# A change to a kernel

A Trainium2 kernel in Tile for eight cores. Each change is traced through the code before it is run; then its result is given, and at the end why.

## The inputs

From the reference program:

~~~python
kernel_name = 'mk_vit_tower_cls_d1_tok_img1024_r4_543267'
~~~

The reference program's inputs, by name, type and shape, before any split over the cores:

~~~text
x: bfloat16 [32, 3, 96, 96]
cls_tok: bfloat16 [1, 1, 256]
L0_tok_cls_token: bfloat16 [1, 1, 256]
L0_tok_cls_pos_embedding: bfloat16 [1, 1, 256]
L0_tok_ln1_g: bfloat16 [768]
L0_tok_ln1_b: bfloat16 [768]
L0_tok_W: bfloat16 [768, 256]
L0_tok_bias: bfloat16 [256]
L0_tok_ln2_g: bfloat16 [256]
L0_tok_ln2_b: bfloat16 [256]
L0_attn_W: bfloat16 [768, 256]
L0_attn_b: bfloat16 [768]
L0_ffn_centroids: bfloat16 [8, 256]
L0_ffn_ln_g: bfloat16 [8, 256]
L0_ffn_ln_b: bfloat16 [8, 256]
L0_ffn_w1: bfloat16 [8, 1024, 256]
L0_ffn_b1: bfloat16 [8, 1024]
L0_ffn_w2: bfloat16 [8, 256, 1024]
L0_ffn_b2: bfloat16 [8, 256]
~~~

## The kernel

This version passes the check below.

~~~python
import numpy as np
import ml_dtypes
from concourse import mybir
import concourse.bass as bass
BF = mybir.dt.bfloat16
F32 = mybir.dt.float32
FR = mybir.dt.float32r
F16 = mybir.dt.float16
OP = mybir.AluOpType
ACTF = mybir.ActivationFunctionType
AX = mybir.AxisListType
G8 = [list(range(8))]
CORES = ("core_a", "core_b", "hbm")
EPS = 1e-5
CAP = 48
NB = CAP // 16
T = 38
def input_shard_spec():
    return {
        "x": (CORES, None, None, None),
        "L0_ffn_ln_g": (CORES, None),
        "L0_ffn_ln_b": (CORES, None),
        "L0_ffn_w1": (CORES, None, None),
        "L0_ffn_b1": (CORES, None),
        "L0_ffn_w2": (CORES, None, None),
    }
def _consts():
    pos = np.arange(36)
    hy, wx = pos // 6, pos % 6
    omega = (1.0 / np.float32(10000.0) ** (np.arange(64, dtype=np.float32) / np.float32(63))).astype(np.float32)
    xx = wx[:, None].astype(np.float32) * omega[None]
    yy = hy[:, None].astype(np.float32) * omega[None]
    pe36 = np.concatenate([np.sin(xx), np.cos(xx), np.sin(yy), np.cos(yy)], 1)
    pe = np.zeros((128, 256), np.float32)
    t_of = np.arange(128) % 64
    i_of = np.arange(128) // 64
    valid = t_of < T
    for i in range(2):
        pe[64 * i + 2:64 * i + 38] = pe36
    nd = np.zeros((2, 128), np.float32)
    for b in range(2):
        nd[b] = valid & ((t_of >= 2) | ((b == 0) & (i_of == 0)))
    dup = lambda b, p: t_of[p] < 2 and not (b == 0 and i_of[p] == 0)
    L = np.zeros((3, 128, 128), np.float32)
    for li, (bs, bd) in enumerate(((0, 0), (0, 1), (1, 1))):
        for p in range(128):
            if not valid[p]:
                continue
            if dup(bd, p):
                if t_of[p] == 1 and bs == 0:
                    L[li, 0, p] = 1.0
                continue
            for q in range(128):
                if nd[bs, q] and (bs < bd or q < p):
                    L[li, q, p] = 1.0
    mask = np.zeros((128, T), np.float32)
    maskt = np.zeros((128, T), np.float32)
    delta = np.zeros((128, T), np.float32)
    s_of = np.arange(T)
    for p in range(128):
        t = t_of[p]
        if t < T:
            mask[p] = np.where(s_of > t, -1e30, 0.0)
            maskt[p] = np.where(t > s_of, -1e30, 0.0)
            delta[p, t] = 1.0
    bones = (i_of[:, None] == i_of[None, :]).astype(np.float32)
    ind = np.zeros((128, 384), np.float32)
    patch = (t_of >= 2) & valid
    ind[0, 128:256] = patch
    ind[1, 256:384] = patch
    ind[2, 256:384] = t_of == 0
    ind[3, 256:384] = t_of == 1
    ind[4, 256:384] = t_of == 1
    pe_hi = pe.astype(ml_dtypes.bfloat16).astype(np.float32)
    pe_lo = pe - pe_hi
    row0 = np.zeros((128, 256), np.float32)
    row0[0, 0:128] = 1.0
    row0[0, 128:256] = ~valid
    e256 = np.tile(256.0 * np.arange(8), (128, 1))
    cb = np.concatenate([ind, pe_hi, pe_lo, row0, mask, maskt, delta, bones, L[0], L[1], L[2], nd[0][:, None], nd[1][:, None], e256], 1)
    kmask = np.zeros((128, 4), np.float32)
    for p in range(128):
        kmask[p, (p % 64) // 16] = 1.0
    cf = np.concatenate([kmask, (nd.T - 1.0) * 1e4, np.tile(np.arange(8.0), (128, 1)), np.eye(128)], 1)
    io = np.tile((256 * np.arange(8)[:, None] + np.arange(CAP)[None]).reshape(-1), (128, 1))
    return cb.astype(ml_dtypes.bfloat16), cf.astype(np.float32), io.astype(np.float16)
def kernel(tc, ins, outs):
    nc = tc.nc
    ET = mybir.EngineType
    with tc.sbuf_pool(name="sb", bufs=1) as pool, tc.psum_pool(name="ps", bufs=8) as pp:
        with tc.manual_schedule(engines={ET.PE, ET.DVE, ET.Activation}):
            _body(tc, nc, ins, outs, pool, pp)
def _body(tc, nc, ins, outs, pool, pp):
    ins = {k: v[(slice(None),) * len(v.shape)] for k, v in ins.items()}
    out = outs[0][:, :, :]
    cb_np, cf_np, io_np = _consts()
    cb_d = nc.inline_tensor(cb_np, name="cbf")
    cf_d = nc.inline_tensor(cf_np, name="cf32")
    io_d = nc.inline_tensor(io_np, name="cio")
    V, S, P, PE, Y = nc.vector, nc.scalar, nc.gpsimd, nc.tensor, nc.sync
    R2 = range(2)
    def sb(shape, dt, name):
        return pool.tile(shape, dt, name=name)
    def ps1(shape, dt, name):
        return pp.tile(shape, dt, name=name, tag="g")
    xt = sb([72, 16, 96], BF, "xt")
    xw = sb([72, 6, 16, 16], BF, "xw")
    idb = sb([128, 128], BF, "idb")
    W = sb([128, 2, 3, 256], BF, "W")
    NCB = cb_np.shape[1]
    cb = sb([128, NCB], BF, "cb")
    cf = sb([128, cf_np.shape[1]], F32, "cf")
    io = sb([128, 8 * CAP], F16, "io")
    wq = sb([128, 6, 256], BF, "wq")
    w1 = sb([128, 8, 256], BF, "w1")
    w2 = sb([128, 2, 1024], BF, "w2")
    gb1 = sb([128, 2, 2, 3], BF, "gb1")
    vec = sb([5, 256], BF, "vec")
    b2t = sb([8, 256], BF, "b2t")
    tbias = sb([1, 256], BF, "tbias")
    rows = sb([128, 768], BF, "rows")
    cen = sb([8, 256], BF, "cen")
    fgb = sb([128, 2, 2], BF, "fgb")
    fb1 = sb([128, 8], BF, "fb1")
    zb = sb([128, 512], BF, "zb")
    onesr = sb([128, 128], FR, "onesr")
    xT = sb([128, 6, 4, 64], FR, "xT")
    xsq = sb([128, 6, 4, 64], FR, "xsq")
    gW = sb([128, 6, 258], FR, "gW")
    V.memset(zb[:], 0.0)
    P.memset(idb[:], 0.0)
    P.affine_select(out=idb[:], in_=idb[:], compare_op=OP.not_equal, fill=1.0, base=0, pattern=[[-1, 128]], channel_multiplier=1)
    V.memset(rows[:], 0.0)
    Y.dma_start(out=xt[:], in_=ins["x"].rearrange("b c (h p) w -> (b c h) p w", p=16))
    S.dma_start(out=gb1[:, 0], in_=ins["L0_tok_ln1_g"].rearrange("(a q c) -> q a c", a=2, c=3))
    Y.dma_start(out=W[:], in_=ins["L0_tok_W"].rearrange("(a q c) d -> q a c d", a=2, c=3))
    S.dma_start(out=gb1[:, 1], in_=ins["L0_tok_ln1_b"].rearrange("(a q c) -> q a c", a=2, c=3))
    S.dma_start(out=tbias[:], in_=ins["L0_tok_bias"].unsqueeze(0))
    S.preload_act_table_set("natural_log_exp_and_others")
    Y.dma_start(out=cb[:], in_=cb_d[:, :])
    for j, (nm_, ap) in enumerate((("L0_tok_ln2_g", None), ("L0_tok_ln2_b", None), ("cls_tok", 0), ("L0_tok_cls_token", 0), ("L0_tok_cls_pos_embedding", 0))):
        P.dma_start(out=vec[j:j + 1], in_=ins[nm_].unsqueeze(0) if ap is None else ins[nm_][0])
    Y.dma_start(out=wq[:], in_=ins["L0_attn_W"].rearrange("(n p) c -> p n c", p=128))
    Y.dma_start(out=rows[0:1, 0:768], in_=ins["L0_attn_b"].unsqueeze(0))
    Y.dma_start(out=cf[:], in_=cf_d[:, :])
    Y.dma_start(out=fgb[:, 0, :], in_=ins["L0_ffn_ln_g"][0].rearrange("(n p) -> p n", p=128))
    Y.dma_start(out=fgb[:, 1, :], in_=ins["L0_ffn_ln_b"][0].rearrange("(n p) -> p n", p=128))
    Y.dma_start(out=w1[:], in_=ins["L0_ffn_w1"][0].rearrange("(n p) d -> p n d", p=128))
    Y.dma_start(out=cen[:], in_=ins["L0_ffn_centroids"])
    Y.dma_start(out=w2[:], in_=ins["L0_ffn_w2"][0].rearrange("(n p) f -> p n f", p=128))
    Y.dma_start(out=io[:], in_=io_d[:, :])
    Y.dma_start(out=fb1[:], in_=ins["L0_ffn_b1"][0].rearrange("(n p) -> p n", p=128))
    Y.dma_start(out=b2t[:], in_=ins["L0_ffn_b2"])
    o = 0
    def cut(n):
        nonlocal o
        o += n
        return cb[:, o - n:o]
    ind = cut(384)[0:5]
    peh, pel = cut(256), cut(256)
    e0 = cut(128)
    inv0 = cut(128)
    mask, maskt, delta = cut(T), cut(T), cut(T)
    bones = cut(128)
    Lm = [cut(128) for _ in range(3)]
    ndc = [cut(1), cut(1)]
    e256 = cut(8)
    kmask = cf[:, 0:4]
    ndb = cf[:, 4:6]
    e8 = cf[:, 6:14]
    idf = cf[:, 14:142]
    xTp = xT[:].rearrange("p c b t -> p (c b) t")
    xsp = xsq[:].rearrange("p c b t -> p (c b) t")
    V.memset(xTp[:, :, 0:2].bitcast(F32), 0.0)
    V.memset(xTp[:, :, 38:64].bitcast(F32), 0.0)
    V.memset(xsp[:, :, 0:2].bitcast(F32), 0.0)
    V.memset(xsp[:, :, 38:64].bitcast(F32), 0.0)
    V.memset(onesr[:].bitcast(F32), 1.0)
    V.memset(gW[:, :, 256:258].bitcast(F32), 1.0)
    epst = sb([128, 2], F32, "epst")
    onesb = sb([1, 128], BF, "onesb")
    V.memset(onesb[:], 1.0)
    V.memset(epst[:, 0:1], EPS)
    V.memset(epst[:, 1:2], EPS * EPS)
    Vt = [sb([128, 16, 17], BF, f"Vt{b}") for b in R2]
    pat = sb([128, 16, 17], BF, "pat")
    P.memset(pat[:], 0.0)
    P.memset(pat[0:1, :, 16:17], 1.0)
    for b in R2:
        P.memset(Vt[b][:, :, 16:17], 1.0)
    wi = [0]
    def warm(n, on=None, w=128):
        src = zb[:, 0:w] if on is None else on
        d = ps1([128, src.shape[1]], F32, f"warm{wi[0]}")
        wi[0] += 1
        for _ in range(n):
            PE.matmul(d[:], lhsT=zb[:, 0:128], rhs=src, start=True, stop=True)
    def bits(t):
        return t[:].bitcast(BF).rearrange("p (n two) -> p n two", two=2)[:, :, 1]
    warm(26)
    xps = [ps1([128, 3, 4, 36], F32, f"xps{a}") for a in range(2)]
    xtv = xt[:].rearrange("q p (w z) -> q w p z", w=6)
    V.tensor_copy(xw[:, 0:3], xtv[:, 0:3])
    V.tensor_copy(xw[:, 3:6], xtv[:, 3:6])
    g1f = sb([128, 6], F32, "g1f")
    S.copy(g1f[:], gb1[:, 0].rearrange("p a c -> p (a c)"))
    Wv = W[:].rearrange("p a c d -> p (a c) d")
    b1f = gb1[:, 1].rearrange("p a c -> p (a c)")
    for a in range(2):
        for w in range(6):
            PE.matmul(xps[a][:, :, :, w::6].rearrange("p c b h -> p b c h"), lhsT=xw[:, w, a * 8:a * 8 + 8].rearrange("q p z -> q (p z)"),
                      rhs=idb[0:72, 0:72], start=True, stop=True)
        if a == 0:
            warm(2)
    ccp = ps1([128, 256], F32, "ccp")
    def pe_cc(ks):
        for k in ks:
            PE.matmul(ccp[:], lhsT=b1f[:, k:k + 1].broadcast_to([128, 128]), rhs=Wv[:, k], start=(k == 0), stop=False)
    pe_cc((0, 1))
    def gwv(k):
        V.tensor_scalar(gW[:, k, 0:256], Wv[:, k], g1f[:, k:k + 1], None, OP.mult)
    def gws(k):
        S.activation(gW[:, k, 0:256], Wv[:, k], ACTF.Copy, scale=g1f[:, k:k + 1])
    def xte(k):
        V.tensor_copy(xT[:, 3 * k:3 * k + 3, :, 2:38], xps[k][:])
    def xse(k):
        S.activation(xsq[:, 3 * k:3 * k + 3, :, 2:38], xps[k][:], ACTF.Square)
    P.tensor_scalar(gW[:, 2, 0:256], Wv[:, 2], g1f[:, 2:3], None, OP.mult)
    gwv(0), gwv(1), xte(0), xte(1)
    gws(3), gws(4), gws(5)
    cbs = sb([128, 256], F32, "cbs")
    xse(0)
    xse(1)
    def rsq(dst, var, eps=None, scale=1.0, bias=0.0):
        S.activation(dst, var, ACTF.Ln, bias=epst[:, 0:1] if eps is None else eps, scale=scale)
        S.activation(dst, dst, ACTF.Exp, scale=-0.5, bias=bias)
    def each(shape, dt, name):
        return [sb(shape, dt, f"{name}{b}") for b in R2]
    F = [128, 256]
    C1 = [128, 1]
    nm, msq, var, r1, r2, ra = (each(C1, F32, n) for n in ("nm", "msq", "var", "r1", "r2", "ra"))
    epm = each(C1, F32, "epm")
    u, z, wg, h, att, h1 = (each(F, F32, n) for n in ("u", "z", "wg", "h", "att", "hh"))
    st = [[sb([128, 6], F32, f"st{s}{b}") for b in R2] for s in range(3)]
    mv = [[sb([128, 2], F32, f"mv{s}{b}") for b in R2] for s in range(2)]
    xs0 = each(F, BF, "xs0")
    xsT = each([128, 2, 128], BF, "xsT")
    q = each([128, 2, 128], BF, "q")
    k_ = each([128, 2, 128], BF, "k")
    km = each([128, 4, 2, 128], BF, "km")
    WT = sb([128, 2, 768], BF, "WT")
    wps = {}
    def pe_wt(c):
        wps[c] = ps1([128, 768], BF, f"wps{c}")
        for n in range(6):
            PE.transpose(wps[c][:, n * 128:(n + 1) * 128], wq[:, n, c * 128:(c + 1) * 128], idb[:])
    yps, xp, qp, kp, vp = {}, {}, {}, {}, {}
    qps = {}
    def xTb(t, k, b):
        return t[:, k, 2 * b:2 * b + 2].rearrange("p i t -> p (i t)")
    def pe_y(b):
        yps[b] = ps1([128, 258], F32, f"yps{b}")
        for k in range(6):
            PE.matmul(yps[b][:], lhsT=xTb(xT, k, b), rhs=gW[:, k], start=(k == 0), stop=(k == 5))
    def pe_q(b):
        qps[b] = ps1([128, 128], F32, f"qps{b}")
        for k in range(6):
            PE.matmul(qps[b][:], lhsT=xTb(xsq, k, b), rhs=onesr[:], start=(k == 0), stop=(k == 5))
    csp = ps1([128, 256], F32, "csp")
    csb = sb([128, 256], F32, "csb")
    for j, k in enumerate((0, 3, 1, 4, 2, 5)):
        PE.matmul(csp[:], lhsT=onesr[:], rhs=gW[:, k, 0:256], start=(j == 0), stop=(j == 5))
    S.activation(csb[:], csp[:], ACTF.Copy, scale=-1.0 / 768)
    pe_y(0)
    pe_q(0)
    pe_cc((2, 3, 4, 5))
    PE.matmul(ccp[:], lhsT=onesb[:], rhs=tbias[:], start=False, stop=True)
    gbp = ps1([128, 2, 256], F32, "gbp")
    PE.matmul(gbp[:, 0], lhsT=ind[:, 128:256], rhs=vec[:], start=True, stop=True)
    PE.matmul(gbp[:, 1], lhsT=ind[:, 256:384], rhs=vec[:], start=True, stop=False)
    PE.matmul(gbp[:, 1], lhsT=idb[:], rhs=peh, start=False, stop=False)
    PE.matmul(gbp[:, 1], lhsT=idb[:], rhs=pel, start=False, stop=True)
    pe_y(1)
    pe_q(1)
    mrp = ps1([1, 128], F32, "mrp")
    for k in range(6):
        PE.matmul(mrp[:], lhsT=onesr[:, 0:1], rhs=xTb(xT, k, 1), start=(k == 0), stop=(k == 5))
    csr = sb([1, 256], FR, "csr")
    mrs = sb([1, 128], FR, "mrs")
    pe_wt(0)
    drep = sb([128, T, 8], BF, "drep")
    P.tensor_copy(drep[:], delta.unsqueeze(2).broadcast_to([128, T, 8]))
    fgf = sb([128, 2], F32, "fgf")
    P.tensor_copy(fgf[:], fgb[:, 0])
    fb1f = sb([128, 8], F32, "fb1f")
    cenm = sb([8, 1], F32, "cenm")
    cens = sb([8, 256], F32, "cens")
    cenc = sb([8, 256], F32, "cenc")
    w1u = sb([128, 2, 1024], BF, "w1u")
    w1T = sb([128, 2, 1024], BF, "w1T")
    w2T = sb([128, 8, 256], BF, "w2T")
    wp1, wp2 = {}, {}
    def pe_w1(c):
        wp1[c] = ps1([128, 1024], BF, f"w1p{c}")
        for n in range(8):
            PE.transpose(wp1[c][:, n * 128:(n + 1) * 128], w1[:, n, c * 128:(c + 1) * 128], idb[:])
    def pe_w2(hh):
        wp2[hh] = ps1([128, 4, 256], BF, f"w2p{hh}")
        for n in range(4):
            for c in range(2):
                PE.transpose(wp2[hh][:, n, c * 128:(c + 1) * 128], w2[:, c, (hh * 4 + n) * 128:(hh * 4 + n + 1) * 128], idb[:])
    def s_msq(b):
        S.activation(msq[b][:], yps[b][:, 256:257], ACTF.Square, scale=1.0 / 768)
    def v_nm(b):
        V.tensor_copy(nm[b][:], yps[b][:, 256:257])
    def v_var(b):
        V.tensor_scalar(epm[b][:], msq[b][:], -1.0, EPS, OP.mult, OP.add)
        V.scalar_tensor_tensor(var[b][:], qps[b][:, 0:1], 1.0 / 768, msq[b][:], OP.mult, OP.max)
    def v_u(b):
        V.scalar_tensor_tensor(u[b][:], csb[:], nm[b][:], yps[b][:, 0:256], OP.mult, OP.add)
    def r_ln1(b):
        rsq(r1[b][:], var[b][:], eps=epm[b][:])
    def v_z(b):
        V.scalar_tensor_tensor(z[b][:], u[0][:] if b == 0 else yps[1][:, 0:256], r1[b][:], cbs[:], OP.mult, OP.add)
    def v_bs(s, b, t):
        V.bn_stats(st[s][b][:], t)
    def v_ba(s, b):
        V.bn_aggr(mv[s][b][:], st[s][b][:])
    def v_w(b):
        V.scalar_tensor_tensor(wg[b][:], z[b][:], mv[0][b][:, 0:1], GB[:, 0], OP.subtract, OP.mult)
    def v_h(b):
        V.scalar_tensor_tensor(h[b][:], wg[b][:], r2[b][:], GB[:, 1], OP.mult, OP.add)
    def v_xs0(b):
        V.tensor_scalar(xs0[b][:], h[b][:], mv[1][b][:, 0:1], ra[b][:], OP.subtract, OP.mult)
    def pe_xp(b):
        xp[b] = ps1([128, 2, 128], BF, f"xp{b}")
        for c in range(2):
            PE.transpose(xp[b][:, c], xs0[b][:, c * 128:(c + 1) * 128], idb[:])
    def ev_w1(eng, c, lo, hi):
        (V.tensor_copy if eng is V else S.copy)(w1u[:, c, lo:hi], wp1[c][:, lo:hi])
    def sc_w1(c):
        P.tensor_scalar(w1T[:, c], w1u[:, c], fgf[:, c:c + 1], None, OP.mult)
    GB = sb([128, 2, 256], F32, "GB")
    s_msq(0)
    v_nm(0)
    v_var(0)
    r_ln1(0)
    S.copy(cbs[:], ccp[:])
    v_u(0)
    S.copy(GB[:], gbp[:])
    S.activation(csr[:], csp[0:1, :], ACTF.Copy, scale=-1.0 / 768)
    v_z(0)
    v_bs(0, 0, z[0][:])
    s_msq(1)
    S.copy(mrs[:], mrp[:])
    PE.matmul(yps[1][:, 0:256], lhsT=mrs[:], rhs=csr[:], start=False, stop=True, skip_group_check=True)
    pe_wt(1)
    pe_w1(0)
    pe_w1(1)
    v_ba(0, 0)
    rsq(r2[0][:], mv[0][0][:, 1:2])
    v_w(0)
    warm(2, bits(wg[0]))
    v_var(1)
    r_ln1(1)
    v_h(0)
    S.copy(WT[:, 0], wps[0][:])
    S.copy(WT[:, 1], wps[1][:])
    v_z(1)
    warm(2, bits(z[1]))
    v_bs(1, 0, h[0][:])
    warm(2, bits(h[0]))
    v_bs(0, 1, z[1][:])
    v_ba(1, 0)
    rsq(ra[0][:], mv[1][0][:, 1:2])
    v_ba(0, 1)
    rsq(r2[1][:], mv[0][1][:, 1:2])
    v_w(1)
    warm(2, bits(wg[1]))
    v_xs0(0)
    pe_xp(0)
    v_h(1)
    S.copy(xsT[0][:], xp[0][:])
    v_bs(1, 1, h[1][:])
    v_ba(1, 1)
    rsq(ra[1][:], mv[1][1][:, 1:2])
    v_xs0(1)
    def pe_qk(b):
        kp[b] = ps1([128, 2, 128], F32, f"kp{b}")
        qp[b] = ps1([128, 2, 128], F32, f"qp{b}")
        for n in (2, 3, 0, 1):
            dst = (qp if n < 2 else kp)[b][:, n % 2]
            PE.matmul(dst, lhsT=rows[:, n * 128:(n + 1) * 128], rhs=e0, start=True, stop=False)
            for c in range(2):
                PE.matmul(dst, lhsT=WT[:, c, n * 128:(n + 1) * 128], rhs=xsT[b][:, c], start=False, stop=(c == 1))
    def pe_v(b):
        vp[b] = ps1([128, 256], F32, f"vp{b}")
        PE.matmul(vp[b][:], lhsT=e0, rhs=rows[:, 512:768], start=True, stop=False)
        for c in range(2):
            PE.matmul(vp[b][:], lhsT=xsT[b][:, c], rhs=WT[:, c, 512:768], start=False, stop=(c == 1))
    def s_Vt(b):
        S.copy(Vt[b][:, :, 0:16], vp[b][:].rearrange("p (h d) -> p h d", d=16))
    def v_km(b, v):
        V.tensor_scalar(km[b][:, v], k_[b][:], kmask[:, v:v + 1], None, OP.mult)
    def s_km(b):
        S.activation(km[b][:, 0], k_[b][:], ACTF.Copy, scale=kmask[:, 0:1])
    mrep = mask.unsqueeze(1).broadcast_to([128, 8, T])
    mtrep = maskt.unsqueeze(1).broadcast_to([128, 8, T])
    sps, stp, negm, Dm, PT = {}, {}, {}, {}, {}
    def pe_M(tab, b, r):
        t = tab[b, r] = ps1([128, 304], F32, f"{'s' if tab is sps else 't'}ps{b}{r}")
        PE.matmul(t[:], lhsT=idb[:], rhs=mrep if tab is sps else mtrep, start=True, stop=False, skip_group_check=True)
    def pe_S(b, r):
        rs = slice(64 * r, 64 * r + 64)
        t = sps[b, r]
        for hf in range(2):
            for i in range(2):
                os_ = slice(64 * i, 64 * i + 64)
                PE.matmul(t[os_, hf * 152:hf * 152 + 152], lhsT=q[b][rs, hf, os_], rhs=km[b][rs, :, hf, 64 * i:64 * i + T],
                          start=False, stop=(hf == 1), skip_group_check=True)
    def v_max(b, r):
        negm[b, r] = sb([128, 8], BF, f"negm{b}{r}")
        V.tensor_reduce(negm[b, r][:], sps[b, r][:].rearrange("p (a s) -> p a s", s=T), AX.X, OP.max, negate=True)
    def v_D(b, r):
        Dm[b, r] = sb([128, T, 8], BF, f"D{b}{r}")
        V.tensor_tensor(Dm[b, r][:], drep[:], negm[b, r][:].unsqueeze(1).broadcast_to([128, T, 8]), OP.mult)
    def pe_ST(b, r):
        rs = slice(64 * r, 64 * r + 64)
        t = stp[b, r]
        for hf in range(2):
            for i in range(2):
                os_ = slice(64 * i, 64 * i + 64)
                for v in range(4):
                    PE.matmul(t[os_, hf * 152 + v * T:hf * 152 + (v + 1) * T], lhsT=km[b][rs, v, hf, os_], rhs=q[b][rs, hf, 64 * i:64 * i + T],
                              start=False, stop=False, skip_group_check=True)
    def pe_D(b, r):
        t = stp[b, r]
        PE.matmul(t[:], lhsT=bones, rhs=Dm[b, r][:].rearrange("p t a -> p a t"), start=False, stop=True, skip_group_check=True)
    def s_exp(b, r):
        t = stp[b, r]
        PT[b, r] = sb([128, 8, T], BF, f"PT{b}{r}")
        S.activation(PT[b, r][:].rearrange("p a t -> p (a t)"), t[:], ACTF.Exp, scale=0.25)
    ops = {}
    def pe_AV(b, rr=(0, 1)):
        if -1 in rr:
            ops[b] = ps1([128, 272], F32, f"op{b}")
            PE.matmul(ops[b][:], lhsT=inv0, rhs=pat[:].rearrange("p h d -> p (h d)"), start=True, stop=False, skip_group_check=True)
        op = ops[b]
        for r in rr:
            for i in range(2 if r >= 0 else 0):
                ks = slice(64 * i, 64 * i + T)
                for rem in range(8):
                    hf, v = divmod(rem, 4)
                    hd = hf * 8 + r * 4 + v
                    PE.matmul(op[ks, hd * 17:hd * 17 + 17], lhsT=PT[b, r][ks, rem], rhs=Vt[b][ks, hd], start=False, stop=True, skip_group_check=True)
    rc = each([128, 16], F32, "rc")
    def v_att(b, j):
        oi = ops[b][:].rearrange("p (h d) -> p h d", d=17)
        if j == 0:
            V.reciprocal(rc[b][:], oi[:, :, 16])
        elif j == 1:
            V.tensor_tensor(att[b][:].rearrange("p (h d) -> p h d", d=16), oi[:, :, 0:16], rc[b][:].unsqueeze(2).broadcast_to([128, 16, 16]), OP.mult)
        else:
            (P if b == 0 else V).tensor_tensor(h1[b][:], h[b][:], att[b][:], OP.add)
    cT = sb([128, 2, 8], F32, "cT")
    def pe_cent():
        for c in range(2):
            PE.transpose(cTp[:, c], cenc[:, c * 128:(c + 1) * 128], idf[0:8, 0:8])
    pe_qk(0)
    S.copy(k_[0][:], kp[0][:])
    S.copy(q[0][:], qp[0][:])
    pe_M(sps, 0, 0), pe_M(sps, 0, 1)
    pe_xp(1)
    for v in (1, 2):
        v_km(0, v)
    V.tensor_copy(xsT[1][:], xp[1][:])
    v_km(0, 3)
    s_km(0)
    pe_v(0)
    s_Vt(0)
    pe_M(sps, 1, 0), pe_M(sps, 1, 1)
    pe_S(0, 0)
    pe_S(0, 1)
    ev_w1(S, 0, 0, 1024)
    sc_w1(0)
    v_max(0, 0)
    v_max(0, 1)
    pe_qk(1)
    S.copy(k_[1][:], kp[1][:])
    S.copy(q[1][:], qp[1][:])
    s_km(1)
    for v in (1, 2, 3):
        v_km(1, v)
    v_D(0, 0)
    v_D(0, 1)
    pe_M(stp, 0, 0), pe_M(stp, 0, 1)
    pe_ST(0, 0)
    pe_ST(0, 1)
    pe_v(1)
    s_Vt(1)
    S.activation(cens[:], cen[:], ACTF.Copy, scale=-1.0 / 256, accum_out=cenm[:])
    P.tensor_scalar(cenc[:], cen[:], cenm[:], None, OP.add)
    pe_S(1, 0)
    pe_S(1, 1)
    pe_D(0, 0)
    s_exp(0, 0)
    pe_D(0, 1)
    s_exp(0, 1)
    v_max(1, 0)
    v_max(1, 1)
    v_D(1, 0)
    v_D(1, 1)
    pe_M(stp, 1, 0), pe_M(stp, 1, 1)
    pe_ST(1, 0)
    pe_ST(1, 1)
    pe_AV(0, (-1,))
    pe_D(1, 0)
    s_exp(1, 0)
    pe_D(1, 1)
    s_exp(1, 1)
    pe_AV(0, (0, 1))
    v_att(0, 0)
    v_att(0, 1)
    pe_AV(1, (-1, 0))
    pe_AV(1, (1,))
    v_att(0, 2)
    v_att(1, 0)
    v_att(1, 1)
    cTp = ps1([128, 2, 8], F32, "cTp")
    pe_cent()
    V.tensor_copy(cT[:], cTp[:])
    S.activation(w1T[:, 1], wp1[1][:], ACTF.Copy, scale=fgf[:, 1:2])
    ev_w1(S, 1, 0, 1024)
    warm(3, w=512)
    mx8 = sb([128, 2, 8], F32, "mx8")
    mx = mx8[:, :, 0]
    ix8 = sb([128, 2, 8], mybir.dt.uint32, "ix8")
    lv = sb([128, 2, 2], F32, "lv")
    s2 = sb([128, 2], F32, "s2")
    slot = sb([128, 2], F32, "slot")
    hT = each([128, 2, 128], F32, "hT")
    ge = each([128, 8], F32, "ge")
    t1 = each([128, 8], F32, "tt")
    m2 = each(C1, F32, "mm")
    ns2 = each(C1, F32, "ns2")
    oh = each([128, 8], BF, "oh")
    Pm = each([128, 8 * CAP], BF, "Pm")
    xn = each(F, BF, "xn")
    base = each(F, F32, "base")
    hp, rawp, posp = {}, {}, {}
    def pe_hT(b):
        hp[b] = ps1([128, 2, 128], F32, f"hp{b}")
        for c in range(2):
            PE.transpose(hp[b][:, c], h1[b][:, c * 128:(c + 1) * 128], idf)
        S.copy(hT[b][:], hp[b][:])
    def pe_raw(b):
        rawp[b] = ps1([128, 8], F32, f"rawp{b}")
        for c in range(2):
            PE.matmul(rawp[b][:], lhsT=hT[b][:, c], rhs=cT[:, c], start=(c == 0), stop=(c == 1))
    def v_bn3(b):
        V.bn_stats(st[2][b][:], h1[b][:])
    def v_lv(b):
        V.bn_aggr(lv[:, b], st[2][b][:])
    def v_oh(b, j):
        if j == 0:
            V.max(mx8[:, b], rawp[b][:])
        elif j == 1:
            V.max_index(ix8[:, b], mx8[:, b], rawp[b][:])
        else:
            V.tensor_tensor(oh[b][:], e8, ix8[:, b, 0:1].broadcast_to([128, 8]), OP.is_equal)
    def pe_pos(b):
        posp[b] = ps1([128, 8], F32, f"posp{b}")
        PE.matmul(posp[b][:], lhsT=idb[:], rhs=e256, start=True, stop=False)
        if b == 1:
            PE.matmul(posp[b][:], lhsT=Lm[1], rhs=oh[0][:], start=False, stop=False)
        PE.matmul(posp[b][:], lhsT=Lm[2 * b], rhs=oh[b][:], start=False, stop=True)
    def v_slot(b, j):
        if j == 0:
            V.tensor_tensor_reduce(out=t1[b][:], in0=oh[b][:], in1=posp[b][:], scale=1.0, scalar=0.0, op0=OP.mult, op1=OP.add, accum_out=slot[:, b:b + 1])
        else:
            V.tensor_scalar(Pm[b][:], io[:], slot[:, b:b + 1], None, OP.is_equal)
    def pe_b1():
        b1p = ps1([128, 8], F32, "b1p")
        for f in range(8):
            for c in range(2):
                PE.matmul(b1p[:, f:f + 1], lhsT=w1u[:, c, f * 128:(f + 1) * 128], rhs=fgb[:, 1, c:c + 1], start=(c == 0), stop=(c == 1))
        return b1p
    def s_rs2():
        S.activation(s2[:], lv[:, :, 1], ACTF.Ln, bias=epst[:, 1:2], scale=1.0 + EPS)
        for b in R2:
            S.activation(s2[:, b:b + 1], s2[:, b:b + 1], ACTF.Exp, scale=-0.5, bias=ndb[:, b:b + 1])
    def v_ns2(b):
        V.scalar_tensor_tensor(ns2[b][:], lv[:, b, 0:1], -1.0, s2[:, b:b + 1], OP.mult, OP.mult)
    def s_xn(b):
        S.activation(xn[b][:], h1[b][:], ACTF.Identity, scale=s2[:, b:b + 1], bias=ns2[b][:])
    dp = {}
    pe_hT(0)
    v_att(1, 2)
    v_bn3(1)
    v_bn3(0)
    v_lv(1)
    v_lv(0)
    pe_hT(1)
    warm(1, w=512)
    pe_raw(0)
    pe_raw(1)
    s_rs2()
    v_oh(0, 0)
    v_oh(0, 1)
    v_ns2(0)
    v_oh(1, 0)
    v_ns2(1)
    v_oh(1, 1)
    v_oh(0, 2)
    v_oh(1, 2)
    warm(1, w=256)
    pe_pos(0)
    pe_pos(1)
    s_xn(0)
    s_xn(1)
    v_slot(0, 0)
    v_slot(1, 0)
    v_slot(0, 1)
    v_slot(1, 1)
    cntp = ps1([128, 8], F32, "cntp")
    PE.matmul(cntp[:], lhsT=ndc[0].broadcast_to([128, 128]), rhs=oh[0][:], start=True, stop=False)
    PE.matmul(cntp[:], lhsT=ndc[1].broadcast_to([128, 128]), rhs=oh[1][:], start=False, stop=True)
    pe_w2(0)
    S.copy(w2T[:, 0:4], wp2[0][:])
    cmx = sb([128, 1], F32, "cmx")
    send = [sb([128, 8, CAP], BF, "send0"), sb([128, 8, CAP + 2], BF, "send1")]
    V.tensor_reduce(cmx[:], cntp[:], AX.X, OP.max)
    V.tensor_copy(send[1][:, :, CAP:CAP + 2], cmx[:].unsqueeze(2).broadcast_to([128, 8, 2]))
    for c in R2:
        dp[c] = ps1([128, 8 * CAP], F32, f"dp{c}")
        for b in R2:
            PE.matmul(dp[c][:], lhsT=xn[b][:, c * 128:(c + 1) * 128], rhs=Pm[b][:], start=(b == 0), stop=(b == 1))
    b1p = pe_b1()
    recv = [sb([128, 8, CAP], BF, "recv0"), sb([128, 8, CAP + 2], BF, "recv1")]
    ysend = [sb([128, 256], BF, f"ysend{k}") for k in range(NB)]
    yr = [sb([128, 256], BF, f"yr{k}") for k in range(NB)]
    fin = each([128, 8, 256], BF, "fin")
    mine = each(F, BF, "mine")
    def extra(r):
        pmx, sx = [], sb([128, 2], F32, f"x{r}slot")
        V.tensor_scalar(sx[:], slot[:], float(-CAP * r), None, OP.add)
        for b in R2:
            pmx.append(sb([128, 8 * CAP], BF, f"x{r}Pm{b}"))
            V.tensor_scalar(pmx[b][:], io[:], sx[:, b:b + 1], None, OP.is_equal)
        sendx = sb([128, 8, 2 * CAP], BF, f"x{r}send")
        recvx = sb([128, 8, 2 * CAP], BF, f"x{r}recv")
        for c in R2:
            dpx = ps1([128, 8 * CAP], F32, f"x{r}dp{c}")
            for b in R2:
                PE.matmul(dpx[:], lhsT=xn[b][:, c * 128:(c + 1) * 128], rhs=pmx[b][:], start=(b == 0), stop=(b == 1))
            V.tensor_copy(sendx[:, :, c * CAP:(c + 1) * CAP], dpx[:].rearrange("p (e j) -> p e j", j=CAP))
        with tc.collective(replica_groups=G8, shared_outs=[recvx[:]], sems=1) as cc:
            n = cc.remote_dma_broadcast_einops(recvx[:], sendx[:], remote_sem=cc.sems[0], rearrange="R p S f -> S p R f")
            cc.wait_inc(cc.sems[0], n, acquire=[recvx[:]])
        hidx = sb([128, 8, 8 * CAP], BF, f"x{r}hid")
        for f in range(8):
            fpx = ps1([128, 8 * CAP], F32, f"x{r}fp{f}")
            for c in R2:
                PE.matmul(fpx[:], lhsT=w1T[:, c, f * 128:(f + 1) * 128], rhs=recvx[:, :, c * CAP:(c + 1) * CAP], start=(c == 0), stop=(c == 1))
            V.tensor_scalar(hidx[:, f], fpx[:], fb1f[:, f:f + 1], 0.0, OP.add, OP.max)
        ysx = sb([128, NB, 256], BF, f"x{r}ys")
        yrx = sb([128, NB, 256], BF, f"x{r}yr")
        for k in range(NB):
            ypx = ps1([128, 256], F32, f"x{r}yp{k}")
            for f in range(8):
                PE.matmul(ypx[:], lhsT=hidx[:, f].rearrange("p (q k) -> p k q", k=NB)[:, k], rhs=w2T[:, f], start=(f == 0), stop=(f == 7))
            V.tensor_copy(ysx[:, k], ypx[:])
        with tc.collective(replica_groups=G8, shared_outs=[yrx[:]], sems=1) as cc:
            n = cc.remote_dma_broadcast_einops(yrx[:], ysx[:], remote_sem=cc.sems[0], rearrange="R (S a) k d -> S (R a) k d")
            cc.wait_inc(cc.sems[0], n, acquire=[yrx[:]])
        for b in R2:
            ptx = ps1([128, NB, 128], BF, f"x{r}pt{b}")
            for k in range(NB):
                PE.transpose(ptx[:, k], pmx[b][:].rearrange("p (q k) -> p k q", k=NB)[:, k], idb[:])
            pmtx = sb([128, NB, 128], BF, f"x{r}pmt{b}")
            V.tensor_copy(pmtx[:], ptx[:])
            fox = ps1([128, 256], F32, f"x{r}fo{b}")
            for k in range(NB):
                PE.matmul(fox[:], lhsT=pmtx[:, k], rhs=yrx[:, k], start=(k == 0), stop=(k == NB - 1))
            V.scalar_tensor_tensor(mine[b][:], fox[:], alpha[:, b:b + 1], mine[b][:], OP.mult, OP.add)
    with tc.collective(replica_groups=G8, shared_outs=[recv[0][:], recv[1][:]] + [t[:] for t in yr] + [t[:] for t in fin], sems=6 + NB) as cc:
        sems = cc.sems
        for c in range(2):
            dst = send[c][:, :, 0:CAP]
            src = dp[c][:].rearrange("p (e j) -> p e j", j=CAP)
            if c == 0:
                V.tensor_copy(dst, src)
            else:
                S.copy(dst, src)
        nr = [cc.remote_dma_broadcast_einops(recv[c][:], send[c][:], remote_sem=sems[0 if c == 0 else 5 + NB], rearrange="R p S f -> S p R f") for c in R2]
        for c in R2:
            cc.wait_inc(sems[0 if c == 0 else 5 + NB], nr[c], acquire=[recv[c][:]])
        flag = sb([1, 1], mybir.dt.int32, "flag")
        r3 = sb([128, 2], F32, "r3")
        alpha = sb([128, 2], F32, "alpha")
        nr3 = sb([128, 2], F32, "nr3")
        def tail(f):
            if f == 0:
                rsq(r3[:], lv[:, :, 1])
            elif f == 2:
                V.tensor_tensor(alpha[:], mx, r3[:], OP.mult)
                V.tensor_scalar(alpha[:], alpha[:], -80.0, None, OP.max)
                V.scalar_tensor_tensor(nr3[:], lv[:, :, 0], -1.0, r3[:], OP.mult, OP.mult)
                V.tensor_scalar(r3[:], r3[:], 1.0, None, OP.add)
            elif f == 3:
                S.activation(alpha[:], alpha[:], ACTF.Exp, scale=-1.0)
            elif f == 4:
                V.tensor_scalar(alpha[:], alpha[:], 1.0, None, OP.add)
                V.reciprocal(alpha[:], alpha[:])
            elif f == 7:
                S.copy(PmT[:], ptp[:])
        V.tensor_tensor(fb1f[:], b1p[:], fb1[:], OP.add)
        pe_w2(1)
        S.copy(w2T[:, 4:8], wp2[1][:])
        ptp = ps1([128, 2, NB, 128], BF, "ptp")
        for b in R2:
            for k in range(NB):
                PE.transpose(ptp[:, b, k], Pm[b][:].rearrange("p (q k) -> p k q", k=NB)[:, k], idb[:])
        PmT = sb([128, 2, NB, 128], BF, "PmT")
        ohp = ps1([8, 2, 128], BF, "ohp")
        for b in R2:
            PE.transpose(ohp[:, b], oh[b][:], idb[:])
        ohT = sb([8, 2, 128], BF, "ohT")
        V.tensor_copy(ohT[:], ohp[:])
        hid = sb([128, 8, 8, CAP], BF, "hid")
        yp = {}
        fps = {}
        def pe_w1f(f, c):
            if c == 0:
                fps[f] = ps1([128, 8 * CAP], F32, f"fp{f}")
            PE.matmul(fps[f][:], lhsT=w1T[:, c, f * 128:(f + 1) * 128], rhs=recv[c][:, :, 0:CAP], start=(c == 0), stop=(c == 1))
        def ev_f(f):
            hv = hid[:, f].rearrange("p r j -> p (r j)")
            if f % 2 == 0:
                V.tensor_scalar(hv, fps[f][:], fb1f[:, f:f + 1], 0.0, OP.add, OP.max)
            else:
                S.activation(hv, fps[f][:], ACTF.Relu, bias=fb1f[:, f:f + 1])
        def pe_y2(k, f):
            if f == 0:
                yp[k] = ps1([128, 256], F32, f"yp{k}")
            PE.matmul(yp[k][:], lhsT=hid[:, f].rearrange("p r j -> p (r j)").rearrange("p (q k) -> p k q", k=NB)[:, k], rhs=w2T[:, f], start=(f == 0), stop=(f == 7))
        nk = {}
        def send_y(k):
            (V.tensor_copy if k != 1 else S.copy)(ysend[k][:], yp[k][:])
            nk[k] = cc.remote_dma_broadcast_einops(yr[k][:], ysend[k][:], remote_sem=sems[5 + k], rearrange="R (S a) d -> S (R a) d")
        for f in (0, 1):
            pe_w1f(f, 0)
        for f in range(8):
            if f > 1:
                pe_w1f(f, 0)
            pe_w1f(f, 1)
            ev_f(f)
            tail(f)
            if f >= 3:
                pe_y2(0, f - 3)
        flagf = sb([1, 1], F32, "flagf")
        V.tensor_reduce(flagf[:], recv[1][0:1, :, CAP], AX.X, OP.max)
        V.tensor_copy(flag[:], flagf[:])
        for b in R2:
            S.activation(base[b][:], h1[b][:], ACTF.Identity, scale=r3[:, b:b + 1], bias=nr3[:, b:b + 1])
        for f in range(2):
            pe_y2(1, f)
        for f in range(5, 8):
            pe_y2(0, f)
        send_y(0)
        for f in range(2, 8):
            pe_y2(1, f)
        send_y(1)
        for f in range(8):
            pe_y2(2, f)
        send_y(2)
        ov_ = out.rearrange("(r b i) t d -> b i t r d", i=2, b=2)
        ns = []
        fo = [ps1([128, 256], F32, f"fo{b}") for b in R2]
        for b in R2:
            PE.matmul(fo[b][:], lhsT=ohT[:, b], rhs=b2t[:], start=True, stop=False)
        for k in range(NB):
            cc.wait_inc(sems[5 + k], nk[k], acquire=[yr[k][:]])
            for b in R2:
                PE.matmul(fo[b][:], lhsT=PmT[:, b, k], rhs=yr[k][:], start=False, stop=(k == NB - 1))
        for b in R2:
            V.scalar_tensor_tensor(mine[b][:], fo[b][:], alpha[:, b:b + 1], base[b][:], OP.mult, OP.add)
            for i in R2:
                sl = slice(64 * i, 64 * i + T)
                ns.append(cc.remote_dma_broadcast_einops(fin[b][sl], mine[b][sl], remote_sem=sems[1 + 2 * b + i], repeat="R p f -> S p R f"))
        for b in R2:
            for i in R2:
                cc.wait_inc(sems[1 + 2 * b + i], ns[2 * b + i], acquire=[fin[b][64 * i:64 * i + T]])
                Y.dma_start(out=ov_[b, i], in_=fin[b][64 * i:64 * i + T])
    cnt = nc.values_load(flag[0:1, 0:1], min_val=0, max_val=146)
    with tc.If(cnt > CAP):
        extra(1)
        with tc.If(cnt > 2 * CAP):
            extra(2)
            with tc.If(cnt > 3 * CAP):
                extra(3)
        fin2 = each([128, 8, 256], BF, "finx")
        for b in R2:
            with tc.collective(replica_groups=G8, shared_outs=[fin2[b][:]], sems=1) as cc:
                n = cc.remote_dma_broadcast_einops(fin2[b][:], mine[b][:], remote_sem=cc.sems[0], repeat="R p f -> S p R f")
                cc.wait_inc(cc.sems[0], n, acquire=[fin2[b][:]])
            for i in R2:
                Y.dma_start(out=ov_[b, i], in_=fin2[b][64 * i:64 * i + T])
~~~

## The check

Each version is built for the chip and then run in the instruction-level simulator with its race detector on. The run must end, and the outputs must be finite and agree with the reference within bounds. A version can fail by a data race, a semaphore race, a deadlock, NaN or inf, wrong values, a read of memory that it has not written, or a refusal by the build. The simulator fills memory that was never written with NaN and refuses most reads of bytes that still belong to an earlier tile. Tile gives a tile its slot at its first write; tiles of one tag take their slots in the order in which the code first writes them, while other ready work may be reordered; a deadlock over slots is found when the kernel is built. The race detector takes semaphore waits and drains, with what follows from them, as order. Queue order serves between TensorE's matmuls and transposes, except in the row-tile case below; on another engine it does not order a compute instruction's write after an earlier compute instruction's read, whatever the distance. It also counts as data races, when nothing orders them, two engines on one PSUM bank and 32-partition quadrant, reads included; two matmuls from different row tiles of one tiling mode into one bank and quadrant; and two Pool instructions in which different Q7 cores both read or both write the same 16 partitions, the cores being counted from each operand's start partition. A wait on an engine's compute instruction covers its earlier compute instructions. Most reads of SBUF or PSUM bytes last written under another tensor's name are refused, padding included.

## Change 1, to the kernel above

~~~diff
--- before.py
+++ after.py
@@ -134,12 +134,16 @@
     Y.dma_start(out=xt[:], in_=ins["x"].rearrange("b c (h p) w -> (b c h) p w", p=16))
     S.dma_start(out=gb1[:, 0], in_=ins["L0_tok_ln1_g"].rearrange("(a q c) -> q a c", a=2, c=3))
     Y.dma_start(out=W[:], in_=ins["L0_tok_W"].rearrange("(a q c) d -> q a c d", a=2, c=3))
-    S.dma_start(out=gb1[:, 1], in_=ins["L0_tok_ln1_b"].rearrange("(a q c) -> q a c", a=2, c=3))
-    S.dma_start(out=tbias[:], in_=ins["L0_tok_bias"].unsqueeze(0))
+    g1f = sb([128, 6], F32, "g1f")
+    Wv = W[:].rearrange("p a c d -> p (a c) d")
     S.preload_act_table_set("natural_log_exp_and_others")
+    Y.dma_start(out=gb1[:, 1], in_=ins["L0_tok_ln1_b"].rearrange("(a q c) -> q a c", a=2, c=3))
     Y.dma_start(out=cb[:], in_=cb_d[:, :])
     for j, (nm_, ap) in enumerate((("L0_tok_ln2_g", None), ("L0_tok_ln2_b", None), ("cls_tok", 0), ("L0_tok_cls_token", 0), ("L0_tok_cls_pos_embedding", 0))):
+        if j == 3:
+            P.tensor_scalar(gW[:, 2, 0:256], Wv[:, 2], g1f[:, 2:3], None, OP.mult)
         P.dma_start(out=vec[j:j + 1], in_=ins[nm_].unsqueeze(0) if ap is None else ins[nm_][0])
+    Y.dma_start(out=tbias[:], in_=ins["L0_tok_bias"].unsqueeze(0))
     Y.dma_start(out=wq[:], in_=ins["L0_attn_W"].rearrange("(n p) c -> p n c", p=128))
     Y.dma_start(out=rows[0:1, 0:768], in_=ins["L0_attn_b"].unsqueeze(0))
     Y.dma_start(out=cf[:], in_=cf_d[:, :])
@@ -200,23 +204,18 @@
     warm(26)
     xps = [ps1([128, 3, 4, 36], F32, f"xps{a}") for a in range(2)]
     xtv = xt[:].rearrange("q p (w z) -> q w p z", w=6)
-    V.tensor_copy(xw[:, 0:3], xtv[:, 0:3])
-    V.tensor_copy(xw[:, 3:6], xtv[:, 3:6])
-    g1f = sb([128, 6], F32, "g1f")
+    V.tensor_copy(xw[:, 0:4], xtv[:, 0:4])
+    S.copy(xw[:, 4:6], xtv[:, 4:6])
     S.copy(g1f[:], gb1[:, 0].rearrange("p a c -> p (a c)"))
-    Wv = W[:].rearrange("p a c d -> p (a c) d")
     b1f = gb1[:, 1].rearrange("p a c -> p (a c)")
     for a in range(2):
         for w in range(6):
             PE.matmul(xps[a][:, :, :, w::6].rearrange("p c b h -> p b c h"), lhsT=xw[:, w, a * 8:a * 8 + 8].rearrange("q p z -> q (p z)"),
                       rhs=idb[0:72, 0:72], start=True, stop=True)
-        if a == 0:
-            warm(2)
     ccp = ps1([128, 256], F32, "ccp")
     def pe_cc(ks):
         for k in ks:
             PE.matmul(ccp[:], lhsT=b1f[:, k:k + 1].broadcast_to([128, 128]), rhs=Wv[:, k], start=(k == 0), stop=False)
-    pe_cc((0, 1))
     def gwv(k):
         V.tensor_scalar(gW[:, k, 0:256], Wv[:, k], g1f[:, k:k + 1], None, OP.mult)
     def gws(k):
@@ -225,12 +224,9 @@
         V.tensor_copy(xT[:, 3 * k:3 * k + 3, :, 2:38], xps[k][:])
     def xse(k):
         S.activation(xsq[:, 3 * k:3 * k + 3, :, 2:38], xps[k][:], ACTF.Square)
-    P.tensor_scalar(gW[:, 2, 0:256], Wv[:, 2], g1f[:, 2:3], None, OP.mult)
-    gwv(0), gwv(1), xte(0), xte(1)
-    gws(3), gws(4), gws(5)
+    xte(0), gwv(0), gwv(1), xte(1), gwv(5)
     cbs = sb([128, 256], F32, "cbs")
-    xse(0)
-    xse(1)
+    xse(0), gws(3), gws(4), xse(1)
     def rsq(dst, var, eps=None, scale=1.0, bias=0.0):
         S.activation(dst, var, ACTF.Ln, bias=epst[:, 0:1] if eps is None else eps, scale=scale)
         S.activation(dst, dst, ACTF.Exp, scale=-0.5, bias=bias)
@@ -268,11 +264,23 @@
             PE.matmul(qps[b][:], lhsT=xTb(xsq, k, b), rhs=onesr[:], start=(k == 0), stop=(k == 5))
     csp = ps1([128, 256], F32, "csp")
     csb = sb([128, 256], F32, "csb")
-    for j, k in enumerate((0, 3, 1, 4, 2, 5)):
-        PE.matmul(csp[:], lhsT=onesr[:], rhs=gW[:, k, 0:256], start=(j == 0), stop=(j == 5))
+    g1b = gb1[:, 0].rearrange("p a c -> p (a c)")
+    def pe_cs(k):
+        PE.matmul(csp[:], lhsT=g1b[:, k:k + 1].broadcast_to([128, 128]), rhs=Wv[:, k], start=(k == 0), stop=(k == 5))
+    def pe_y0(k):
+        PE.matmul(yps[0][:], lhsT=xTb(xT, k, 0), rhs=gW[:, k], start=(k == 0), stop=(k == 5))
+    def pe_q0(k):
+        PE.matmul(qps[0][:], lhsT=xTb(xsq, k, 0), rhs=onesr[:], start=(k == 0), stop=(k == 5))
+    yps[0] = ps1([128, 258], F32, "yps0")
+    qps[0] = ps1([128, 128], F32, "qps0")
+    for k in range(6):
+        pe_cs(k)
     S.activation(csb[:], csp[:], ACTF.Copy, scale=-1.0 / 768)
-    pe_y(0)
-    pe_q(0)
+    pe_q0(0), pe_q0(1), pe_q0(2)
+    pe_y0(0), pe_y0(1), pe_y0(2)
+    pe_cc((0, 1))
+    pe_y0(3), pe_y0(4), pe_y0(5)
+    pe_q0(3), pe_q0(4), pe_q0(5)
     pe_cc((2, 3, 4, 5))
     PE.matmul(ccp[:], lhsT=onesb[:], rhs=tbias[:], start=False, stop=True)
     gbp = ps1([128, 2, 256], F32, "gbp")
@@ -281,13 +289,12 @@
     PE.matmul(gbp[:, 1], lhsT=idb[:], rhs=peh, start=False, stop=False)
     PE.matmul(gbp[:, 1], lhsT=idb[:], rhs=pel, start=False, stop=True)
     pe_y(1)
-    pe_q(1)
     mrp = ps1([1, 128], F32, "mrp")
     for k in range(6):
         PE.matmul(mrp[:], lhsT=onesr[:, 0:1], rhs=xTb(xT, k, 1), start=(k == 0), stop=(k == 5))
+    pe_q(1)
     csr = sb([1, 256], FR, "csr")
     mrs = sb([1, 128], FR, "mrs")
-    pe_wt(0)
     drep = sb([128, T, 8], BF, "drep")
     P.tensor_copy(drep[:], delta.unsqueeze(2).broadcast_to([128, T, 8]))
     fgf = sb([128, 2], F32, "fgf")
@@ -321,7 +328,7 @@
     def r_ln1(b):
         rsq(r1[b][:], var[b][:], eps=epm[b][:])
     def v_z(b):
-        V.scalar_tensor_tensor(z[b][:], u[0][:] if b == 0 else yps[1][:, 0:256], r1[b][:], cbs[:], OP.mult, OP.add)
+        V.scalar_tensor_tensor(z[b][:], u[0][:] if b == 0 else yps[1][:, 0:256], r1[b][:], ccp[:] if b == 0 else cbs[:], OP.mult, OP.add)
     def v_bs(s, b, t):
         V.bn_stats(st[s][b][:], t)
     def v_ba(s, b):
@@ -345,15 +352,16 @@
     v_nm(0)
     v_var(0)
     r_ln1(0)
+    v_u(0)
+    S.activation(csr[:], csp[0:1, :], ACTF.Copy, scale=-1.0 / 768)
+    S.copy(GB[:], gbp[:])
     S.copy(cbs[:], ccp[:])
-    v_u(0)
-    S.copy(GB[:], gbp[:])
-    S.activation(csr[:], csp[0:1, :], ACTF.Copy, scale=-1.0 / 768)
     v_z(0)
     v_bs(0, 0, z[0][:])
     s_msq(1)
     S.copy(mrs[:], mrp[:])
     PE.matmul(yps[1][:, 0:256], lhsT=mrs[:], rhs=csr[:], start=False, stop=True, skip_group_check=True)
+    pe_wt(0)
     pe_wt(1)
     pe_w1(0)
     pe_w1(1)
@@ -364,15 +372,15 @@
     v_var(1)
     r_ln1(1)
     v_h(0)
-    S.copy(WT[:, 0], wps[0][:])
-    S.copy(WT[:, 1], wps[1][:])
+    v_bs(1, 0, h[0][:])
+    warm(2, bits(h[0]))
+    v_ba(1, 0)
     v_z(1)
     warm(2, bits(z[1]))
-    v_bs(1, 0, h[0][:])
-    warm(2, bits(h[0]))
+    S.copy(WT[:, 0], wps[0][:])
+    rsq(ra[0][:], mv[1][0][:, 1:2])
+    S.copy(WT[:, 1], wps[1][:])
     v_bs(0, 1, z[1][:])
-    v_ba(1, 0)
-    rsq(ra[0][:], mv[1][0][:, 1:2])
     v_ba(0, 1)
     rsq(r2[1][:], mv[0][1][:, 1:2])
     v_w(1)
~~~

### Trace

1. The hunks in order.
 - DMA block: `g1f` and `Wv` are now created here. The `gb1[:, 1]` and `tbias` loads move from S to Y. `P.tensor_scalar(gW[:, 2, 0:256], Wv[:, 2], g1f[:, 2:3], ...)` moves into the `vec` loop, before the DMA of j = 3.
 - Patch block: `xw` is split 4/2 between V and S. The old `g1f`/`Wv` definitions, one `warm(2)` and the early `pe_cc((0, 1))` go.
 - gW block: the Pool scaling is removed from its old place, `gwv(5)` replaces `gws(5)`, and the order of `xte`/`xse` changes.
 - csp block: the column sums now come from `g1b` and `Wv`. The `yps0` and `qps0` groups are interleaved with `pe_cc`.
 - `pe_q(1)` moves behind `mrp`, and `pe_wt(0)` moves down.
 - `v_z(0)` reads `ccp` from PSUM.
 - The evacuations of `csr`, `GB` and `cbs`, then the `WT` copies and the `v_bs`/`v_ba` calls, are reordered.

2. DMA moves. `gb1[:, 1]` is first read by `pe_cc((0, 1))`, and `tbias` by the closing `ccp` matmul. Both loads still precede those reads in the code, so Tile sees a write followed by a read and supplies the wait. The buffers and shapes are unchanged, and a plain load is legal on either queue.

3. The moved Pool instruction. Question: who has written its operands when it is traced?
 - The loop runs j = 0, 1, 2 with only DMAs. At j = 3 the `P.tensor_scalar` is traced, then the DMA of `vec[3:4]`, then j = 4.
 - `Wv[:, 2]` is a view of `W`. `Y.dma_start(out=W[:], ...)` stands a few lines above, so that read has a producer.
 - `gW[:, 2, 0:256]` is the output. The later memset of `gW[:, :, 256:258]` covers other columns.
 - `g1f[:, 2:3]` is the [128, 1] scalar. The lines above give only `g1f = sb([128, 6], F32, "g1f")`, which creates a tile and writes nothing.
 - The only writer anywhere is `S.copy(g1f[:], gb1[:, 0].rearrange("p a c -> p (a c)"))`. It comes after the whole DMA block, after `warm(26)` and after the two `xw` copies.

4. Question: can scheduling put the copy before the Pool read? Tile derives dependencies from the history of accesses as the code traces them. When the Pool read is traced, `g1f` has no writer in its history, so no read-after-write edge exists. When `S.copy` is traced later it finds an earlier reader, so the edge runs from the Pool read to the copy: the write must follow the read. Pool is outside `manual_schedule(engines={ET.PE, ET.DVE, ET.Activation})`, but freedom to reorder does not reverse such an edge. So the read precedes the only write on every schedule. `g1f` gets its slot at its first write, which is that same copy, so at the Pool read it has no bytes of its own. The access is to memory never written under this name. If the simulator let it through as NaN, the NaN would pass into `gW[:, 2]` and on into `yps`, but the bad read comes first.

5. The `xw` split. V writes w = 0..3 and S writes w = 4..5, which together cover the six columns the loop reads. The S copy is bf16 SBUF to SBUF on 72 partitions and legal. It closes.

6. Coverage of `gW`: k = 0, 1, 5 on V, k = 3, 4 on S, k = 2 on Pool. All six are written, though k = 2 with the scalar of step 3.

7. The csp group: `start=(k == 0)` to `stop=(k == 5)` with lhsT `g1b[:, k:k + 1].broadcast_to([128, 128])`. It is bf16 against bf16 `Wv`, the form `pe_cc` already uses with `b1f`. `gb1[:, 0]` is loaded by S before it. The sum uses unrounded products g·W, a small difference from summing the float32r `gW`. Each of `csp`, `qps0`, `yps0` and `ccp` is its own tile and so its own bank, which means that a `start` in one does not clear another's written bits. That agrees with the Trainium skill's "PSUM — Partial Sum Buffer", where the cleared zone stays inside one bank.

8. PSUM slots, tag "g", 8 slots. First writes now run: warm0, xps0, xps1, csp, qps0, yps0, ccp, gbp, which is eight. Then yps1, mrp and qps1 need the slots of warm0, xps0 and xps1. These are released by the warm matmuls and by the `xte`/`xse` reads, all traced earlier. `wps0`, `wps1`, `w1p0` and `w1p1` come after the `mrs`/`csr` matmul. They need the releases of csp, qps0, yps0, ccp or gbp, given by `csr`, `v_var(0)`, `v_u(0)`, `v_z(0)` with the `cbs` copy, and `GB`. None of those readers waits on the transposes. The next warm tile then takes `mrp`'s slot or one of the five. No cycle appears.

9. `v_z(0)`: in0 is `u[0]` in SBUF and in1 is `ccp` in PSUM, so there is one PSUM tensor. `v_z(1)` has `yps[1]` in PSUM and `cbs` in SBUF. Both keep the one-PSUM-input rule of the same skill page. `S.copy(cbs[:], ccp[:])` and the V read touch one bank from two engines, but Tile orders any same-bank pair of two engines within a tensor.

10. The reordered tail. `v_bs(1, 0)` follows `v_h(0)`, and `v_ba(1, 0)` follows it and precedes `rsq(ra[0])`. Each `WT` copy follows its `pe_wt`, and `pe_qk` comes later. Each value still has its writer traced first.

11. Weighing. Steps 2 and 5 to 10 leave no fault; the csp change alters only rounding. Step 4 is certain on every schedule and early: the Pool scaling reads `g1f` before its single writer. The forecast is a failure as a read of memory never written. NaN further on is the same fault seen later, and a refusal while building is the less likely form.

Verdict before the run: it reads memory that it has not written, or goes out of bounds (chance of passing: 3 in 100).

### Result

The version read memory that it had not written, or went out of bounds.

~~~text
concourse.bass_interp.WorkerFailure: Worker process crashed during simulation: 1 (exit code 1), 2 (exit code 1), 3 (exit code 1), 4 (exit code 1), 5 (exit code 1), 6 (exit code 1), 7 (exit code 1), 8 (exit code 1)
Worker 1 raised RuntimeError: Attempt to read data for sbuf tensor g1f_134 (id: 29) accessed memory that's uninitialized
(The other workers' errors are in this exception's `raised`, and on stderr.)
~~~

## Trying a fix

Steps 3 and 4 name this fault: the message's `g1f_134` is the [128, 6] tile `g1f`, read uninitialized by the moved Pool scaling. A repair can trace `S.copy(g1f[:], ...)` before that read. Moving the copy up behind the table preload keeps the Pool scaling inside the `vec` loop.

~~~diff
--- before.py
+++ after.py
@@ -138,4 +138,5 @@
     Wv = W[:].rearrange("p a c d -> p (a c) d")
     S.preload_act_table_set("natural_log_exp_and_others")
+    S.copy(g1f[:], gb1[:, 0].rearrange("p a c -> p (a c)"))
     Y.dma_start(out=gb1[:, 1], in_=ins["L0_tok_ln1_b"].rearrange("(a q c) -> q a c", a=2, c=3))
     Y.dma_start(out=cb[:], in_=cb_d[:, :])
@@ -207,5 +208,4 @@
     V.tensor_copy(xw[:, 0:4], xtv[:, 0:4])
     S.copy(xw[:, 4:6], xtv[:, 4:6])
-    S.copy(g1f[:], gb1[:, 0].rearrange("p a c -> p (a c)"))
     b1f = gb1[:, 1].rearrange("p a c -> p (a c)")
     for a in range(2):
~~~

The copy now follows the load of `gb1[:, 0]` and precedes the Pool read, so Tile adds both read-after-write waits. The scalar engine waits for one load before its `xw` copy, and no producer of that load waits on it. No tile or byte is added. What remains is a fault hidden behind the first, such as a PSUM slot cycle or the reordered evacuations; the traced order shows none. Chance of passing: 90 in 100.

The patched version passed the check.

The run confirms that the patched version reads only written memory and agrees with the reference; it was not run on a chip. The patch cures the fault and keeps the Pool scaling inside the `vec` loop. It gives up one freedom: the scalar engine's `xw` copy now queues behind the gain copy and its load. Issuing the Pool line below the old place of the copy would also mend it, at the cost of its early place.

## Why change 1 failed

Tile forms dependencies from the history of accesses as the code issues them. A read therefore waits only for writes issued above it, and a later write can only be ordered behind it. Before the change the Pool line stood below the copy, which protected it.

A chip would be harmed too (not run): by the code, nothing puts the gain into those bytes before the Pool engine uses them, so column block 2 of `gW` would be scaled by leftover bytes.

The trace in hindsight. The forecast was right, and by the right cause; steps 3 and 4 decided it. The patched version keeps the `xw` split, the `g1b` column sums and the `ccp` read in `v_z(0)`, so the doubts closed in steps 5, 7 and 9 are settled for the simulator. The slot question of step 8 is settled likewise.

The count in step 8 holds on a recount. The first writes from `warm0` to `gbp` fill the eight slots, `warm0` included, and `yps1`, `mrp` and `qps1` then need the slots of `warm0`, `xps0` and `xps1`. The four transpose tiles use four of the five slots released next, so the fifth and that of `mrp` are left for the next warm tile.

To carry over. When an instruction is moved earlier in Tile code, check for each operand it reads that the line writing it still stands above; a `tile()` call placed above the read gives it no value and no dependency.
